# A change to a kernel

A Trainium2 kernel in raw Bass. Each change is traced through the code before it is run; then its result is given, and at the end why.

## The inputs

From the reference program:

~~~python
kernel_name = 'mk_gps_d1_gnn_r8_4760b7'
~~~

The reference program's inputs, by name, type and shape:

~~~text
x: float32 [6250, 256]
src: int32 [206250]
dst: int32 [206250]
L0_gnn_W: float32 [256, 256]
L0_gnn_b: float32 [256]
L0_gnn_a_src: float32 [4, 64]
L0_gnn_a_dst: float32 [4, 64]
L0_mix_Wqkv: float32 [768, 256]
L0_mix_ln1_g: float32 [256]
L0_mix_ln1_b: float32 [256]
L0_mix_W1: float32 [256, 256]
L0_mix_b1: float32 [256]
L0_mix_W2: float32 [256, 256]
L0_mix_b2: float32 [256]
L0_mix_ln2_g: float32 [256]
L0_mix_ln2_b: float32 [256]
L0_ffn_sW1: float32 [256, 256]
L0_ffn_sb1: float32 [256]
L0_ffn_sW2: float32 [256, 128]
L0_ffn_sb2: float32 [128]
L0_ffn_sW3: float32 [128, 256]
L0_ffn_sb3: float32 [256]
L0_ffn_eW1: float32 [4, 256, 128]
L0_ffn_eb1: float32 [4, 128]
L0_ffn_eW2: float32 [4, 128, 64]
L0_ffn_eb2: float32 [4, 64]
L0_ffn_eW3: float32 [4, 64, 256]
L0_ffn_eb3: float32 [4, 256]
L0_ffn_gW: float32 [256, 4]
L0_ffn_gb: float32 [4]
~~~

## The kernel

This version passes the check below. Parts that the changes do not touch are left out, as marked.

~~~python
import numpy as np
import concourse.bass as bass
from concourse import mybir
from contextlib import ExitStack
F32, BF16, I32, U16 = mybir.dt.float32, mybir.dt.bfloat16, mybir.dt.int32, mybir.dt.uint16
ALU = mybir.AluOpType
ACT = mybir.ActivationFunctionType
AX = mybir.AxisListType
ds = bass.ds
P = 128
N, C, H = 6250, 256, 4
HD = C // H
E_ALL = 206250
NB = -(-N // P)
TAIL = N - (NB - 1) * P
# ... lines 16 to 21 stand in the diff
TE_LAST = E_ALL - (P - 1) * TE
SUB = 31
SUBS = (16, 15)
FIRST_UNITS, PART_UNITS = 2, 10
# ... lines 26 to 28 left out
GR = G * P
GROUPS = 4
LOTS = 6
IT_MAX = -(-((E_ALL + NB * (GR - 1)) // GR) // (LOTS * GROUPS)) + 2 * ITERS
NG = (IT_MAX * LOTS + 4) * GROUPS
BLK_COLS = -(-NG // P)
# ... lines 35 to 38 left out
TINY_SUM, BOUND_GAP, LOWER_BY, MAX_SWEEPS = 1e-20, 46.0, 40.0, 16000
# ... lines 40 to 42 left out
SH1, SH2, EH1, EH2, NE = 256, 128, 128, 64, 4
# ... lines 44 to 47 left out
def wait_freed(engine, semaphore, count):
    if not (isinstance(count, int) and count == 0):
        engine.wait_ge(semaphore, count)
# ... lines 51 to 54 left out
def stage_sort_and_mix(nc, A, sh):
    ctx = ExitStack()
    with ctx:
        sb = lambda name, shape, dt=F32: ctx.enter_context(nc.sbuf_tensor(name, shape, dt))
        sem = lambda name: ctx.enter_context(nc.semaphore(name))
# ... lines 60 to 67 left out
        at = [0]
        def carve(words):
            at[0] += words
            return spare[:, at[0] - words:at[0]]
        src_i = carve(TE).bitcast(I32)
        dst_i = carve(TE).bitcast(I32)
        int_tmp = carve(TE).bitcast(I32)
        bucket = carve(TE // 2).bitcast(BF16)
        hit = [carve(TE // 2).bitcast(BF16) for i in range(2)]
# ... lines 77 to 83 stand in the diff
        grp_i = sb("grp_i", [P, NBK], I32)
        grp_end = sb("grp_end", [P, NBK])
        base = sb("base", [P, NBK])
        carry = sb("carry", [P, NBK])
        grp_no = sb("grp_no", [P, BLK_COLS])
        grp_blk = sb("grp_blk", [P, BLK_COLS])
        grp_blk_i = sb("grp_blk_i", [P, BLK_COLS], I32)
        it_cmp = sb("it_cmp", [P, ITERS, IT_MAX])
        it_end = sb("it_end", [P, ITERS + 1])
        it_least = sb("it_least", [P, ITERS])
        before = sb("before", [P, P])
# ... lines 95 to 103 left out
        b_row = sb("b_row", [1, C + 2 * H])
        g_w = sb("g_w", [P, 2, C + 2 * H])
        b1_col = sb("b1_col", [P, 2])
        b2_row = sb("b2_row", [1, C])
# ... lines 108 to 113 stand in the diff
        std = sb("std", [P, BATCH])
        inv = sb("inv", [P, BATCH])
        xT = sb("xT", [P, 2, W4])
        wh = sb("wh", [P, BATCH, C + 2 * H])
# ... lines 118 to 121 left out
        q_min = sb("q_min", [P, 2, W4])
        qT = sb("qT", [P, 2, W4])
# ... lines 124 to 126 left out
        (s_pads_set, s_src, s_dst, s_x, s_xtail, s_w, s_misc, s_fill, s_filled, s_const) = map(sem, (
            "s_pads_set", "s_src", "s_dst", "s_x", "s_xtail", "s_w", "s_misc", "s_fill", "s_filled", "s_const"))
# ... lines 129 to 131 left out
        (s_var, s_std, s_xn, s_tr, s_xT, s_g, s_wh, s_tab, s_kv, s_kmin, s_kexp, s_vc, s_kk, s_acc, s_nd) = map(sem, (
            "s_var", "s_std", "s_xn", "s_tr", "s_xT", "s_g", "s_wh", "s_tab", "s_kv", "s_kmin", "s_kexp", "s_vc",
            "s_kk", "s_acc", "s_nd"))
        (s_bd, s_tr2, s_xT2, s_q, s_qmin, s_qexp, s_qT, s_t, s_var2, s_std2, s_x1, s_tr3, s_xT3, s_h, s_h1, s_y2,
# ... lines 136 to 142 left out
        def _(sp):
# ... lines 144 to 148 left out
            sp.dma_start(w_nat[:, 0:6, :], A["L0_mix_Wqkv"].rearrange("(a p) c -> p a c", p=P)).then_inc(s_w, 16)
            for i, name in enumerate(("L0_gnn_W", "L0_mix_W1", "L0_mix_W2")):
                sp.dma_start(w_nat[:, 6 + 2 * i:8 + 2 * i, :],
                             A[name].rearrange("(a p) c -> p a c", p=P)).then_inc(s_w, 16)
            for i, name in enumerate(("L0_gnn_a_dst", "L0_gnn_a_src")):
                for h in range(H):
                    sp.dma_start(a_mat[HD * (h % 2):HD * (h % 2) + HD, h // 2, H * i + h:H * i + h + 1],
                                 A[name][h, :].rearrange("(d a) -> d a", a=1)).then_inc(s_misc, 16)
            sp.dma_start(b_row[:, 0:C], A["L0_gnn_b"].rearrange("(a c) -> a c", a=1)).then_inc(s_misc, 16)
            sp.dma_start(b2_row[:, :], A["L0_mix_b2"].rearrange("(a c) -> a c", a=1)).then_inc(s_misc, 16)
            for dst, name in ((b_col, "L0_gnn_b"), (b1_col, "L0_mix_b1")):
                for a in range(2):
                    sp.dma_start(dst[:, a:a + 1],
                                 A[name][a * P:(a + 1) * P].rearrange("(p a) -> p a", a=1)).then_inc(s_misc, 16)
            for i, name in enumerate(("ln1_g", "ln1_b", "ln2_g", "ln2_b")):
                sp.dma_start(ln[:, i, :], A["L0_mix_" + name].partition_broadcast(P)).then_inc(s_misc, 16)
            sp.dma_start(x[:, 0:NB - 1, :],
                         A["x"][0:(NB - 1) * P, :].rearrange("(b p) c -> p b c", p=P)).then_inc(s_x, 16)
            sp.dma_start(x[0:TAIL, NB - 1, :], A["x"][(NB - 1) * P:N, :]).then_inc(s_x, 16)
            sp.dma_start(sh["table"][NO_TARGET:NO_TARGET + 1, :],
                         x[0:1, NB:NB + 2, :].rearrange("p b c -> p (b c)")[:, 0:TB]).then_inc(s_zero_row, 16)
# ... lines 170 to 173 left out
            def columns(it):
                first = 0
                for half, n in enumerate(SUBS):
                    wait_freed(sp, s_scat[half], it * (16 * n))
                    sp.dma_start(stage_pos[half][:, :], pos[:, ds(it * SUB + first, n)]).then_inc(s_staged[half], 16)
# ... lines 179 to 184 left out
            sp.dma_start(sh["blk_dram"].rearrange("(p r) -> p r", r=BLK_COLS), grp_blk_i[:, :]).then_inc(s_blkd, 16)
# ... lines 186 to 198 left out
            def step(ins):
                done[0] += 1
                ins.then_inc(s_pool, 1)
                pool.wait_ge(s_pool, done[0])
# ... lines 203 to 230 left out
        def _(dve):
            v = nc.vector
            done = [0]
            def step(ins):
                done[0] += 1
                ins.then_inc(s_dve, 1)
                dve.wait_ge(s_dve, done[0])
            last_t = slice(TE_LAST, TE)
            v.memset(src_i[96:P, last_t], NB * P).then_inc(s_pads_set, 1)
            v.memset(dst_i[96:P, last_t], 0).then_inc(s_pads_set, 1)
            v.memset(a_mat[:, :, :], 0.0).then_inc(s_pads_set, 1)
            v.memset(x[:, NB - 1:NBP, :], 0.0).then_inc(s_pads_set, 1)
# ... lines 243 to 246 left out
            with dve.Fori(0, NBK // BUCKETS_A_TURN) as turn:
                for i in range(BUCKETS_A_TURN):
                    b = turn * BUCKETS_A_TURN + i
                    if i >= 2:
                        dve.wait_ge(s_counts, b - 1)
                    v.tensor_scalar(hit[i % 2], bucket, iota_row[:, ds(b, 1)], 0.0, ALU.is_equal, ALU.add,
                                    accum_out=counts[:, ds(b, 1)]).then_inc(s_counts, 1)
                dve.wait_ge(s_counts, (turn + 1) * BUCKETS_A_TURN)
# ... lines 255 to 257 left out
            step(v.tensor_copy(payload[:, :, 0], dst_i))
            dve.wait_ge(s_base, 1)
            step(v.tensor_scalar(totals[:, :], banks[7][:, 0:NBK], float(GR - 1), None, ALU.add))
            step(v.tensor_copy(grp_i[:, :], totals[:, :]))
# ... lines 262 to 267 stand in the diff
            step(v.tensor_scalar(carry[:, :], base[:, :], -1.0, None, ALU.add))
            def part_places(first, width, number):
                def counted(ins):
                    done[0] += 1
                    ins.then_inc(s_dve, 1)
                with dve.Fori(0, NBK // BUCKETS_A_TURN) as turn:
                    done[0] = 0
                    dve.sem_clear(s_dve)
                    for pair in range(BUCKETS_A_TURN // 2):
                        buckets = [turn * BUCKETS_A_TURN + 2 * pair + i for i in range(2)]
                        so_far = 8 * pair
                        for i, b in enumerate(buckets):
                            if pair:
                                dve.wait_ge(s_dve, so_far - (0 if i else 3))
                            counted(v.tensor_scalar(hit[i][:, 0:width], bucket[:, ds(first, width)],
                                                    iota_row[:, ds(b, 1)], None, ALU.is_equal))
                        for i, b in enumerate(buckets):
                            dve.wait_ge(s_dve, so_far + 1 + i)
                            counted(v.tensor_tensor_scan(running[i][:, 0:width], hit[i][:, 0:width],
                                                         hit[i][:, 0:width], carry[:, ds(b, 1)],
                                                         ALU.add, ALU.bypass))
# ... lines 289 to 291 left out
                        counted(v.tensor_copy(carry[:, ds(buckets[0], 1)], running[0][:, width - 1:width]))
                        dve.wait_ge(s_dve, so_far + 4)
                        counted(v.tensor_copy(carry[:, ds(buckets[1], 1)], running[1][:, width - 1:width]))
                        dve.wait_ge(s_dve, so_far + 5)
                        counted(v.copy_predicated(places[:, 0:width], hit[1][:, 0:width].bitcast(U16),
                                                  running[1][:, 0:width]))
                    dve.wait_ge(s_dve, done[0])
                v.tensor_copy(pos[:, ds(first, width)], places[:, 0:width]).then_inc(s_pos, 1)
                dve.wait_ge(s_pos, number)
# ... lines 301 to 321 stand in the diff
            with dve.Fori(0, PARTS) as part:
                part_places(part * PART + FIRST_UNITS * SUB, PART, part + 2)
            done[0] = 0
# ... lines 325 to 328 left out
            step(v.memset(valid[:, NB - 1:NBP], 0.0))
            step(v.tensor_copy(valid[:, NB - 1:NB], tail_rows[:, :]))
# ... lines 331 to 333 left out
            dve.wait_ge(s_x, 32)
            dve.wait_ge(s_filled, 32)
            def one_turn(it):
                done[0] = 0
                dve.sem_clear(s_dve)
                for u in range(BATCH):
                    v.bn_stats(stats[:, u, :], x[:, ds(it * BATCH + u, 1), :].rearrange("p a c -> p (a c)"))\
# ... lines 341 to 347 left out
                v.tensor_scalar(inv[:, :], mv[:, :, 1], EPS_LN, None, ALU.add).then_inc(s_var, 1)
                dve.wait_ge(s_std, it + 1)
# ... lines 350 to 357 left out
                for u in range(BATCH):
# ... lines 359 to 362 left out
                    v.tensor_copy(vv[:, u % 2, :, P:P + 1],
                                  valid[:, ds(it * BATCH + u, 1)].unsqueeze(1).broadcast_to([P, 2, 1])).then_inc(s_nd, 1)
# ... lines 365 to 377 left out
            def one_turn(it):
                done[0] = 0
                dve.sem_clear(s_dve)
                def norm(count, gamma):
# ... lines 382 to 389 left out
                    v.tensor_scalar(inv[:, :], mv[:, :, 1], EPS_LN, None, ALU.add).then_inc(s_var2, 1)
                    dve.wait_ge(s_std2, it * 2 + count)
# ... lines 392 to 398 left out
                v.tensor_copy(y[:, :, :], xn[:, ds(it * BATCH, BATCH), :]).then_inc(s_xc, 1)
# ... lines 400 to 435 left out
        def _(act):
# ... lines 437 to 446 left out
            def one_turn(it):
                act.wait_ge(s_var, it + 1)
                s.activation(std[:, :], inv[:, :], ACT.Sqrt).then_inc(s_std, 1)
                act.wait_ge(s_tr, it + 1)
                for k in range(2):
                    last = s.copy(xT[:, k, :], banks[k][:, :])
                last.then_inc(s_xT, 1)
                for u in range(BATCH):
# ... lines 455 to 461 left out
                    s.activation(k_exp[:, u % 2, :], k_min[:, u % 2, :], ACT.Exp).then_inc(s_kexp, 1)
# ... lines 463 to 472 left out
            def one_turn(it):
# ... lines 474 to 477 left out
                for m in range(2):
                    act.wait_ge(s_qmin, it * 2 + m + 1)
                    s.activation(q_min[:, m, :], q_min[:, m, :], ACT.Exp).then_inc(s_qexp, 1)
                act.wait_ge(s_var2, it * 2 + 1)
                s.activation(std[:, :], inv[:, :], ACT.Sqrt).then_inc(s_std2, 1)
# ... lines 483 to 486 left out
                for m in range(2):
                    act.wait_ge(s_h, it * 2 + m + 1)
                    s.activation(qT[:, m, :], banks[2 + m][:, :], ACT.Gelu, bias=b1_col[:, m:m + 1]).then_inc(s_h1, 1)
                act.wait_ge(s_var2, it * 2 + 2)
                s.activation(std[:, :], inv[:, :], ACT.Sqrt).then_inc(s_std2, 1)
                if not isinstance(it, int):
                    mixed_out(it - 1)
            def mixed_out(it):
                act.wait_ge(s_mixed, it + 1)
                act.wait_ge(s_gwc, 1)
                act.dma_start(sh["mixed"][ds(it * W4, W4), :].rearrange("(b p) c -> p b c", p=P),
                              x[:, ds(it * BATCH, BATCH), :]).then_inc(s_mout, 16)
            first_and_rest(act, ITERS, one_turn)
            mixed_out(ITERS - 1)
            act.wait_ge(s_mout, 16 * ITERS)
            act.wait_ge(s_tab, 16 * ITERS)
        @block.tensor
        def _(pe):
# ... lines 505 to 523 left out
            t.matmul(banks[7][:, 64:64 + NBK], before[:, :], counts[:, :], start=True, stop=True).then_inc(s_base, 1)
            pe.wait_ge(s_gwc, 1)
            pe.wait_ge(s_kv0, 1)
            def one_turn(it):
# ... lines 528 to 531 left out
                last.then_inc(s_tr, 1)
                pe.wait_ge(s_xT, it + 1)
# ... lines 534 to 555 left out
            def one_turn(it):
# ... lines 557 to 585 left out
                pe.wait_ge(s_h1, it * 2 + 2)
# ... lines 587 to 593 left out
def stage_edges_and_feed_forward(nc, A, sh):
# ... lines 595 to 597 left out
    with ctx:
        sb = lambda name, shape, dt=F32: ctx.enter_context(nc.sbuf_tensor(name, shape, dt))
        sem = lambda name: ctx.enter_context(nc.semaphore(name))
        sems = lambda name, n: [sem(f"{name}{i}") for i in range(n)]
        banks = [ctx.enter_context(nc.psum_tensor(f"bank2_{i}", [P, 512], F32)) for i in range(8)]
        t8, ad, blk, bounds = sh["t8"], sh["ad"], sh["blk"], sh["bounds"]
# ... lines 604 to 628 left out
        s_col, s_gath, s_sel, s_mul = (sems(n, LOTS) for n in ("s_col", "s_gath", "s_sel", "s_mul"))
        s_row, s_as, s_d, s_p, s_main = (sems(n, 2) for n in ("s_row", "s_as", "s_d", "s_p", "s_main"))
# ... lines 631 to 642 left out
        lower = sb("lower", [P, NE, NE])
        recip = sb("recip", [P, BATCH, H])
        stats, mv = sb("stats3", [P, BATCH, 6]), sb("mv3", [P, BATCH, 2])
        std, inv = sb("std3", [P, BATCH]), sb("inv3", [P, BATCH])
        x = sb("x_batch", [P, BATCH, C])
        xf = sb("xf", [P, BATCH, C])
        xo = xf
        xT = sb("xT3", [P, 2, W4])
        top = sb("top", [P, BATCH])
        gate = sb("gate", [P, BATCH, NE])
        gate_e = sb("gate_e", [P, BATCH, NE])
        cmp = sb("cmp", [P, BATCH, NE, NE])
        cmp2 = sb("cmp2", [P, BATCH, NE, NE])
        wgt = sb("wgt", [P, BATCH, NE])
        wT = sb("wT3", [NE + 1, W4])
        h2, he1, he2 = sb("h2", [P, W4]), sb("he1", [P, NE, W4]), sb("he2", [P, 2, W4])
        h1 = he2
        (s_w, s_xin, s_var, s_std, s_xf, s_tr, s_xT, s_lg, s_lgs, s_ex, s_ga, s_ga2, s_wg, s_wt, s_wT) = map(sem, (
            "f_w", "f_xin", "f_var", "f_std", "f_xf", "f_tr", "f_xT", "f_lg", "f_lgs", "f_ex", "f_ga", "f_ga2",
            "f_wg", "f_wt", "f_wT"))
        (s_p1, s_h1, s_p2, s_h2, s_q1, s_he1, s_q2, s_he2, s_wb, s_hw, s_o, s_x, s_out) = map(sem, (
            "f_p1", "f_h1", "f_p2", "f_h2", "f_q1", "f_he1", "f_q2", "f_he2", "f_wb", "f_hw", "f_o", "f_x", "f_out"))
        s_pool, s_set, s_ff, s_bn = sem("f_pool"), sem("f_set"), sem("f_dve"), sem("f_bn")
        bank_nodes, bank_scores, bank_sums, f0, f1, f2, f3 = (
# ... lines 667 to 680 stand in the diff
            engine.sem_clear(semaphore)
        def collect(engine, group):
            with engine.Fori(0, engine.value_load(plan[0:1, 1:2], min_val=1, max_val=NG)) as g:
                group(g)
        def sweeps(engine, group, end_sweep=None):
            count = engine.value_load(plan[0:1, 0:1], min_val=1, max_val=MAX_SWEEPS)
            groups = engine.value_load(plan[0:1, 1:2], min_val=1, max_val=NG)
            with engine.Fori(0, count) as sweep:
                with engine.Fori(0, groups) as g:
# ... lines 690 to 692 left out
        def all_segments(engine, lot, piece):
            def bound(k, before_last=0):
                return engine.value_load(bounds[0:1, ds(k, 1)], min_val=2, max_val=IT_MAX - 1 - before_last)
            for l in range(LOTS):
                lot(0, l, lambda slot: None)
# ... lines 698 to 717 stand in the diff
                wait_freed(sp, s_gath[l], it * (16 * TILES))
                wait_freed(sp, s_sel[l], it)
                sp.dma_start(col[l][:, :, :, :],
                             sh["list"][ds((it * LOTS + l) * (TILES * P), TILES * P), :]
                             .rearrange("(g p k) w -> p g (k w)", g=GROUPS, p=P)).then_inc(s_col[l], 16)
            def group_column(g, signal):
                sp.dma_start(sweep_col[:, :, :], sh["list"][ds(g * GR, GR), :]
                             .rearrange("(p k) w -> p (k w)", p=P)).then_inc(signal, 16)
            def edge_scores(g):
                return sh["edge_scores"][ds(g * GR, GR), :].rearrange("(p k) h -> p k h", p=P)
# ... lines 728 to 736 left out
            for l in range(LOTS):
# ... lines 738 to 761 left out
            end = sp.value_load(bounds[0:1, ITERS:ITERS + 1], min_val=2, max_val=IT_MAX - 1)
# ... lines 763 to 768 left out
        def _(pool):
# ... lines 770 to 796 left out
            g.affine_select(out=expert_rows[:, :], in_=expert_rows[:, :], compare_op=ALU.is_ge, fill=0.0, base=0,
                            pattern=[[1, NE * EH2]], channel_multiplier=-EH2).then_inc(s_pool, 1)
            pool.wait_ge(s_pool, 2)
            g.affine_select(out=expert_rows[:, :], in_=expert_rows[:, :], compare_op=ALU.is_gt, fill=0.0, base=EH2,
                            pattern=[[-1, NE * EH2]], channel_multiplier=EH2).then_inc(s_set, 1)
            g.memset(lower[:, :, :], 1.0).then_inc(s_pool, 1)
            pool.wait_ge(s_pool, 3)
            g.affine_select(out=lower[:, :, :], in_=lower[:, :, :], compare_op=ALU.is_gt, fill=0.0, base=0,
                            pattern=[[1, NE], [-1, NE]], channel_multiplier=0).then_inc(s_set, 1)
            end = pool.value_load(bounds[0:1, ITERS:ITERS + 1], min_val=2, max_val=IT_MAX - 1)
# ... lines 807 to 813 left out
        def _(pe):
            t = nc.tensor
            def spread(it, l, q):
                pe.wait_ge(s_row[l % 2], 16 * (it * (LOTS // 2) + l // 2) + 16)
                wait_freed(pe, s_dist, (it * LOTS + l) * 2 + q)
# ... lines 819 to 821 left out
            def by_node(it, l):
                wait_freed(pe, s_d[(l + 1) % 2], it * (LOTS // 2) + (l + 1) // 2)
                pe.wait_ge(s_ot, (it * LOTS + l) * 2 + 2)
                for g, b in enumerate(blocks_of(mybir.EngineType.PE, it, l)):
                    for k in range(G):
                        tile = g * G + k
                        last = t.matmul(bank_scores[:, 8 * tile:8 * tile + 8], onehot_t[:, l % 2, tile, :],
                                        t8[:, ds(b, 1), :].rearrange("p a w -> p (a w)"), start=True, stop=True)
                last.then_inc(s_as[l % 2], 1)
            def sums(it, l, groups):
                for g in groups:
                    pe.wait_ge(s_mul[l], it * GROUPS + g + 1)
                    wait_freed(pe, s_sum[(g + 2) % GROUPS], it * LOTS + l + g // 2)
# ... lines 835 to 838 left out
            def lot(it, l, piece):
                spread(*after(it, l, 3), 0)
                sums(it, l, (0, 1))
                spread(*after(it, l, 3), 1)
                sums(it, l, (2, 3))
                piece(2 * l)
                by_node(*after(it, l, 2))
                piece(2 * l + 1)
            def dense(bank, pairs, signal):
                for i, (left, right) in enumerate(pairs):
                    last = t.matmul(bank, left, right, start=i == 0, stop=i == len(pairs) - 1)
                last.then_inc(signal, 1)
            def first_layer(bank, e, it):
# ... lines 852 to 859 stand in the diff
                last.then_inc(s_q2, 1)
            def output(u, experts):
                us, bank = slice(P * u, P * u + P), out_banks[u]
                if not experts:
                    t.matmul(bank[:, 0:C], h2[:, us], sW3[:, :], start=True, stop=False)
                    t.matmul(bank[:, 0:C], wT[:, us], bias3[:, :], start=False, stop=False)
                else:
# ... lines 867 to 883 stand in the diff
                                                           (ones_row[:, :], gb[:, :]))):
                            last = t.matmul(f2[:, NE * u:NE * u + NE], left, right, start=i == 0, stop=i == 2)
                    last.then_inc(s_lg, 1)
                    for m in range(2):
# ... lines 888 to 919 stand in the diff
                        output(u, False)
                elif slot == 11:
                    for u in range(2, blocks):
                        output(u, True)
            def sweep_products(g):
# ... lines 925 to 929 left out
                block_of = pe.value_load(blk[0:1, ds(g, 1)], min_val=0, max_val=NB - 1)
                for k in range(G):
                    last = t.matmul(bank_scores[:, 8 * k:8 * k + 8], onehot_t[:, 0, k, :],
                                    t8[:, ds(block_of, 1), :].rearrange("p a w -> p (a w)"), start=True, stop=True)
# ... lines 934 to 952 left out
        def _(act):
            s = nc.scalar
            def load_row(it, l):
                act.dma_start(row[l % 2][:, :, :], sh["list"][ds((it * LOTS + l) * (TILES * P), TILES * P), :]
                              .rearrange("(a e) w -> a e w", a=1)).then_inc(s_row[l % 2], 16)
            def transposed(it, l):
                n, m = it * LOTS + l, it * (LOTS // 2) + l // 2
# ... lines 960 to 967 left out
            def weights(it, l):
                m = it * (LOTS // 2) + l // 2
                act.wait_ge(s_d[l % 2], m + 1)
                wait_freed(act, s_main[l % 2], m * GROUPS)
                s.activation(weighted[:, l % 2, :, C:TB], e[:, l % 2, :, :], ACT.Exp).then_inc(s_p[l % 2], 1)
            def lot(it, l, piece):
                transposed(*after(it, l, 3))
                piece(2 * l)
                weights(*after(it, l, 2))
                piece(2 * l + 1)
            def load_x(k):
                act.dma_start(x[:, :, :], sh["mixed"][ds(k * W4, W4), :].rearrange("(b p) c -> p b c", p=P))\
                    .then_inc(s_xin, 16)
# ... lines 981 to 1028 stand in the diff
            load_row(0, 0)
            load_row(0, 1)
            act.wait_ge(s_plan, 1)
            sweeps(act, sweep_weights)
            act.wait_ge(s_ready, 1)
            for l in range(2):
                transposed(0, l)
# ... lines 1036 to 1048 stand in the diff
            v = nc.vector
            done = [0]
            def step(ins):
                done[0] += 1
                ins.then_inc(s_dve, 1)
                dve.wait_ge(s_dve, done[0])
# ... lines 1055 to 1057 left out
            step(v.tensor_scalar(node_sum[:, :, :], ad[:, :, :], -1.0, None, ALU.mult))
            v.tensor_reduce(ad_max[:, 0:H], ad[:, 0:NB, :].rearrange("p b h -> p h b"), AX.X, ALU.max)\
                .then_inc(s_max, 1)
            v.tensor_reduce(ad_max[:, H:2 * H], node_sum[:, 0:NB, :].rearrange("p b h -> p h b"), AX.X, ALU.max)\
                .then_inc(s_max, 1)
            dve.wait_ge(s_top, 1)
            step(v.tensor_tensor(t8[:, :, H:2 * H], t8[:, :, 0:H],
                                 ad_top[:, 0:H].unsqueeze(1).broadcast_to([P, NBP, H]), ALU.add))
            step(v.scalar_tensor_tensor(t8[:, :, H:2 * H], t8[:, :, H:2 * H], SLOPE, t8[:, :, H:2 * H],
                                        ALU.mult, ALU.max))
            step(v.tensor_tensor(spread_of[:, :], ad_top[:, 0:H], ad_top[:, H:2 * H], ALU.add))
            step(v.tensor_reduce(plan_f[:, 0:1], spread_of[:, :], AX.X, ALU.max))
            step(v.tensor_scalar(too_wide[:, :], plan_f[:, 0:1], BOUND_GAP, None, ALU.is_gt))
# ... lines 1071 to 1080 left out
            def sweep_group(g):
# ... lines 1082 to 1100 left out
                v.memset(top[:, :], 0.0).then_inc(w_used, 1)
# ... lines 1102 to 1110 left out
            def weigh(it, l):
# ... lines 1112 to 1115 left out
                v.tensor_tensor(onehot[:, i, :, :], iota_row[:, :].unsqueeze(1).broadcast_to([P, TILES, P]),
                                within.broadcast_to([P, TILES, P]), ALU.is_equal).then_inc(s_sel[l], 1)
# ... lines 1118 to 1125 left out
            def product(it, l, g):
                i, tiles = l % 2, slice(g * G, g * G + G)
                dve.wait_ge(s_p[i], it * (LOTS // 2) + l // 2 + 1)
                v.tensor_tensor(weighted[:, i, tiles, 0:C].rearrange("p k (a d) -> p k a d", d=HD),
                                gathered[:, l, tiles, 0:C].rearrange("p k (a d) -> p k a d", d=HD),
                                weighted[:, i, tiles, C:TB].unsqueeze(3).broadcast_to([P, G, H, HD]),
                                ALU.mult).then_inc(s_mul[l], 1)
            def add(it, l, g, block):
                if g:
                    dve.wait_ge(s_sum[g - 1], it * LOTS + l + 1)
                dve.wait_ge(s_main[l % 2], (it * (LOTS // 2) + l // 2) * GROUPS + g + 1)
                dve.wait_ge(s_ready, 1)
                place = acc[:, ds(block, 1), :].rearrange("p a c -> p (a c)")
                v.tensor_tensor(place, place, bank_sums[g % 2][:, 0:TB], ALU.add).then_inc(s_sum[g], 1)
            def lot(it, l, piece):
                blocks = blocks_of(mybir.EngineType.DVE, it, l)
                for half in range(2):
                    for g in (2 * half, 2 * half + 1):
                        add(it, l, g, blocks[g])
                        product(*after(it, l, 1), g)
                    if half:
                        dve.wait_ge(s_sum[GROUPS - 1], it * LOTS + l + 1)
                        weigh(*after(it, l, 2))
# ... lines 1149 to 1154 stand in the diff
                    ff_done[0] = 0
# ... lines 1156 to 1172 stand in the diff
                elif slot == 2:
                    for u in range(2, n):
                        v.bn_stats(stats[:, u, :], x[:, u, :]).then_inc(s_bn, 1)
                    dve.wait_ge(s_bn, n)
                    for u in range(n):
                        v.bn_aggr(mv[:, u, :], stats[:, u, :]).then_inc(s_bn, 1)
# ... lines 1179 to 1185 stand in the diff
                    for u in range(n):
                        last = v.tensor_scalar(xf[:, u, :], x[:, u, :], mv[:, u, 0:1], inv[:, u:u + 1],
# ... lines 1188 to 1206 stand in the diff
                    step(v.tensor_tensor(cmp2[:, :, :, :], cmp2[:, :, :, :],
                                         lower[:, :, :].unsqueeze(1).broadcast_to([P, BATCH, NE, NE]), ALU.mult))
# ... lines 1209 to 1215 stand in the diff
                    step(v.reciprocal(top[:, :], top[:, :]))
                    v.tensor_tensor(wgt[:, :, :], wgt[:, :, :], top[:, :].unsqueeze(2).broadcast_to([P, BATCH, NE]),
# ... lines 1218 to 1230 stand in the diff
                product(0, 0, g)
            weigh(0, 1)
            dve.wait_ge(s_set, 2)
            all_segments(dve, lot, piece)
LOADS3 = 9 + 3 * NE + 4
PIECES = 2 * LOTS
FF_STEPS = 16
def graph_layer(nc, A):
    ctx = ExitStack()
    with ctx:
        sb = lambda name, shape, dt=F32: ctx.enter_context(nc.sbuf_tensor(name, shape, dt))
        sh = {
            "ident": sb("ident", [P, P]), "iota_row": sb("iota_row", [P, P]), "ones_row": sb("ones_row", [1, P]),
            "node_col": sb("node_col", [P, 1]),
            "t8": sb("t8", [P, NBP, 2 * H]), "ad": sb("ad", [P, NBP, H]), "blk": sb("blk", [1, P * BLK_COLS], I32), "bounds": sb("bounds", [1, ITERS + 1], I32),
# ... lines 1246 to 1249 left out
            "blk_dram": nc.dram_tensor("blk_dram", (P * BLK_COLS,), I32, kind="Internal").ap(),
# ... lines 1251 to 1271 left out
~~~

## The check

Each version is built for the chip and then run in the instruction-level simulator with its race detector on. The run must end, and the outputs must be finite and agree with the reference within bounds. A version can fail by a data race, a semaphore race, a deadlock, NaN or inf, wrong values, a read of memory that it has not written, or a refusal by the build. The simulator fills memory that was never written with NaN and refuses most reads of bytes that still belong to an earlier tile. The race detector takes semaphore waits and drains, with what follows from them, as order. Queue order serves between TensorE's matmuls and transposes, except in the row-tile case below; on another engine it does not order a compute instruction's write after an earlier compute instruction's read, whatever the distance. It also counts as data races, when nothing orders them, two engines on one PSUM bank and 32-partition quadrant, reads included; two matmuls from different row tiles of one tiling mode into one bank and quadrant; and two Pool instructions in which different Q7 cores both read or both write the same 16 partitions, the cores being counted from each operand's start partition. A wait on an engine's compute instruction covers its earlier compute instructions. Most reads of SBUF or PSUM bytes last written under another tensor's name are refused, padding included.

## Change 1, to the kernel above

~~~diff
--- before.py
+++ after.py
@@ -16,6 +16,7 @@
 BATCH = 4
 NBP = -(-NB // BATCH) * BATCH
 ITERS = NBP // BATCH
+TAIL_BATCH, LAST_BATCH = ITERS - 1, ITERS - 2
 W4 = BATCH * P
 NBK = NB + 1
 TE = -(-E_ALL // P)
@@ -77,7 +78,7 @@
         running = [carve(PART).bitcast(I32) for i in range(2)]
         places = carve(PART).bitcast(I32)
         pad_rows = carve(2 * (LIST // (2 * P))).rearrange("p (r w) -> p r w", w=2)
-        grp_cmp = carve(BLK_COLS * NB)
+        grp_cmp = carve(BLK_COLS * (NB - 1))
         assert at[0] <= NBP * C
         counts = sb("counts", [P, NBK])
         totals = sb("totals", [P, NBK])
@@ -108,6 +109,7 @@
         ln = sb("ln", [P, 4, C])
         valid = sb("valid", [P, NBP])
         tail_rows = sb("tail_rows", [P, 1])
+        tail_groups = sb("tail_groups", [P, 1])
         kv_bd = sb("kv_bd", [P, 2, KVC])
         stats = sb("stats", [P, BATCH, 6])
         mv = sb("mv", [P, BATCH, 2])
@@ -262,6 +264,9 @@
             step(v.tensor_scalar(grp_i[:, :], grp_i[:, :], GR.bit_length() - 1, None, ALU.logical_shift_right))
             step(v.tensor_copy(totals[:, :], grp_i[:, :]))
             step(v.tensor_tensor_scan(grp_end[:, :], totals[:, :], totals[:, :], 0.0, ALU.add, ALU.bypass))
+            step(v.tensor_copy(tail_groups[:, :], totals[:, NB - 1:NB]))
+            step(v.tensor_scalar(grp_end[:, 0:NB - 1], grp_end[:, 0:NB - 1], tail_groups[:, 0:1], None, ALU.add))
+            step(v.tensor_copy(grp_end[:, NB - 1:NB], tail_groups[:, :]))
             step(v.tensor_tensor(totals[:, :], grp_end[:, :], totals[:, :], ALU.subtract))
             step(v.memset(totals[:, NB:NBK], float(NG)))
             step(v.scalar_tensor_tensor(base[:, :], totals[:, :], float(GR), banks[7][:, 64:64 + NBK], ALU.mult, ALU.add))
@@ -301,21 +306,23 @@
             part_places(0, FIRST_UNITS * SUB, 1)
             done[0] = 0
             dve.sem_clear(s_dve)
-            ge = grp_cmp.rearrange("p (r b) -> p r b", b=NB)
-            step(v.tensor_tensor(ge, grp_no[:, :].unsqueeze(2).broadcast_to([P, BLK_COLS, NB]),
-                                 grp_end[:, 0:NB].unsqueeze(1).broadcast_to([P, BLK_COLS, NB]), ALU.is_ge))
+            ge = grp_cmp.rearrange("p (r b) -> p r b", b=NB - 1)
+            step(v.tensor_tensor(ge, grp_no[:, :].unsqueeze(2).broadcast_to([P, BLK_COLS, NB - 1]),
+                                 grp_end[:, 0:NB - 1].unsqueeze(1).broadcast_to([P, BLK_COLS, NB - 1]), ALU.is_ge))
             step(v.tensor_reduce(grp_blk[:, :], ge, AX.X, ALU.add))
-            step(v.tensor_scalar(grp_blk[:, :], grp_blk[:, :], float(NB - 1), None, ALU.min))
+            step(v.tensor_scalar(grp_no[:, :], grp_no[:, :], tail_groups[:, 0:1], None, ALU.is_lt))
+            step(v.tensor_scalar(grp_no[:, :], grp_no[:, :], float(NB - 1), None, ALU.mult))
+            step(v.tensor_tensor(grp_blk[:, :], grp_blk[:, :], grp_no[:, :], ALU.add))
             v.tensor_copy(grp_blk_i[:, :], grp_blk[:, :]).then_inc(s_blk, 1)
             for k in range(ITERS):
-                last_block = min(BATCH * k + BATCH, NB) - 1
+                last_block = BATCH * k - 1 if k else NB - 1
                 last = v.tensor_scalar(it_cmp[:, k, :], iota_row[:, 0:IT_MAX], float(LOTS * GROUPS),
                                        grp_end[:, last_block:last_block + 1], ALU.mult, ALU.is_lt)
             step(last)
             step(v.memset(it_end[:, 0:1], 1.0))
             step(v.tensor_reduce(it_end[:, 1:ITERS + 1], it_cmp[:, :, :], AX.X, ALU.add))
             step(v.memset(it_least[:, :], 2.0))
-            step(v.memset(it_least[:, ITERS - 1:ITERS], 1.0))
+            step(v.memset(it_least[:, 1:2], 1.0))
             step(v.tensor_tensor_scan(it_cmp[:, :, 0], it_least[:, :], it_end[:, 1:ITERS + 1], 0.0, ALU.add, ALU.max))
             step(v.tensor_copy(it_end[:, 1:ITERS + 1], it_cmp[:, :, 0]))
             step(v.tensor_copy(sh["bounds"][:, :], it_end[0:1, :]))
@@ -667,14 +674,18 @@
             banks[0], banks[1], banks[2:4], banks[4], banks[5], banks[6], banks[7])
         out_banks = (f1, f2, f0, f3)
         block = ctx.enter_context(nc.Block())
-        def blocks_in(it):
-            return NB - it * BATCH if isinstance(it, int) and it == ITERS - 1 else BATCH
+        def is_tail(batch):
+            return isinstance(batch, int) and batch == TAIL_BATCH
+        def blocks_in(batch):
+            return 1 if is_tail(batch) else BATCH
+        def turn_of(batch):
+            return (0, 0) if is_tail(batch) else (batch + 1, batch * BATCH + 1)
         def after(it, l, lots):
             return it + (l + lots) // LOTS, (l + lots) % LOTS
         def blocks_of(engine, it, l):
             _, values = nc.values_load_multi_w_load_instructions(
                 blk[0:1, ds((it * LOTS + l) * GROUPS, GROUPS)], engines=[engine], min_val=0, max_val=NB - 1,
-                skip_runtime_bounds_check_because="stage 1 clamps the blocks to NB - 1")
+                skip_runtime_bounds_check_because="a count of NB - 1 blocks at the most")
             return values
         def take(engine, semaphore, count):
             engine.wait_ge(semaphore, count)
@@ -698,20 +709,20 @@
             with engine.Fori(1, bound(1)) as it:
                 for l in range(LOTS):
                     lot(it, l, lambda slot: None)
-            with engine.Fori(0, ITERS - 2) as k:
-                begin, end = bound(k + 1, 2), bound(k + 2)
+            for slot in range(PIECES):
+                piece(slot, TAIL_BATCH)
+            with engine.Fori(bound(1), bound(2)) as it:
+                for l in range(LOTS):
+                    lot(it, l, lambda slot: None)
+            with engine.Fori(0, LAST_BATCH) as k:
+                begin, end = bound(k + 2, 2), bound(k + 3)
                 for l in range(LOTS):
                     lot(begin, l, lambda slot: piece(slot, k))
                 with engine.Fori(engine.snap(begin + 1), end) as it:
                     for l in range(LOTS):
                         lot(it, l, lambda slot: None)
             for slot in range(PIECES):
-                piece(slot, ITERS - 2)
-            with engine.Fori(bound(ITERS - 1), bound(ITERS)) as it:
-                for l in range(LOTS):
-                    lot(it, l, lambda slot: None)
-            for slot in range(PIECES):
-                piece(slot, ITERS - 1)
+                piece(slot, LAST_BATCH)
         @block.sync
         def _(sp):
             def column(it, l):
@@ -852,8 +863,9 @@
                 w = P * blocks_in(it)
                 dense(bank[:, 0:w], [(eW1[:, e, k, :], xT[:, k, 0:w]) for k in range(2)], s_q1)
             def second_layer(bank, a, it):
+                turn, before = turn_of(it)
                 w = P * blocks_in(it)
-                pe.wait_ge(s_he1, it * NE + 2 * a + 2)
+                pe.wait_ge(s_he1, turn * NE + 2 * a + 2)
                 for e in range(2 * a, 2 * a + 2):
                     last = t.matmul(bank[64 * (e % 2):64 * (e % 2) + 64, 0:w], eW2[:, e, :], he1[:, e, 0:w],
                                     start=True, stop=True)
@@ -867,17 +879,18 @@
                     t.matmul(bank[:, 0:C], he2[:, 0, us], eW3[:, 0, :], start=False, stop=False)
                     t.matmul(bank[:, 0:C], he2[:, 1, us], eW3[:, 1, :], start=False, stop=True).then_inc(s_o, 1)
             def piece(slot, it):
+                turn, before = turn_of(it)
                 blocks = blocks_in(it)
                 w = P * blocks
                 if slot == 3:
-                    pe.wait_ge(s_xf, it + 1)
-                    wait_freed(pe, s_x, it * BATCH)
+                    pe.wait_ge(s_xf, turn + 1)
+                    wait_freed(pe, s_x, before)
                     for k in range(2):
                         for u in range(blocks):
                             last = t.transpose((f0, f1)[k][:, P * u:P * u + P], xf[:, u, P * k:P * k + P], ident[:, :])
                     last.then_inc(s_tr, 1)
                 elif slot == 4:
-                    pe.wait_ge(s_xT, it + 1)
+                    pe.wait_ge(s_xT, turn + 1)
                     for u in range(blocks):
                         us = slice(P * u, P * u + P)
                         for i, (left, right) in enumerate(((xT[:, 0, us], gW[:, 0, :]), (xT[:, 1, us], gW[:, 1, :]),
@@ -888,32 +901,32 @@
                         dense((f0, f1)[m][:, 0:w], [(sW1[:, k, P * m:P * m + P], xT[:, k, 0:w]) for k in range(2)], s_p1)
                 elif slot == 5:
                     first_layer(f3, 0, it)
-                    pe.wait_ge(s_lgs, it + 1)
+                    pe.wait_ge(s_lgs, turn + 1)
                     first_layer(f2, 1, it)
                 elif slot == 6:
-                    pe.wait_ge(s_h1, it * 2 + 2)
+                    pe.wait_ge(s_h1, turn * 2 + 2)
                     dense(f0[:, 0:w], [(sW2[:, k, :], h1[:, k, 0:w]) for k in range(2)], s_p2)
                     first_layer(f1, 2, it)
                 elif slot == 7:
-                    pe.wait_ge(s_he1, it * NE + 1)
+                    pe.wait_ge(s_he1, turn * NE + 1)
                     first_layer(f3, 3, it)
                     second_layer(f2, 0, it)
                 elif slot == 8:
-                    pe.wait_ge(s_h2, it + 1)
-                    pe.wait_ge(s_wg, it + 1)
+                    pe.wait_ge(s_h2, turn + 1)
+                    pe.wait_ge(s_wg, turn + 1)
                     for u in range(blocks):
                         last = t.transpose(f0[0:NE, P * u:P * u + P], wgt[:, u, :], ident[:, :])
                     last.then_inc(s_wt, 1)
                     second_layer(f1, 1, it)
                 elif slot == 9:
-                    pe.wait_ge(s_wT, it + 1)
+                    pe.wait_ge(s_wT, turn + 1)
                     for a in range(2):
                         dense((f0, f3)[a][:, 0:w], [(expert_rows[:, P * a:P * a + P], wT[:, 0:w])], s_wb)
-                    pe.wait_ge(s_he2, it * 2 + 2)
+                    pe.wait_ge(s_he2, turn * 2 + 2)
                     for u in range(min(blocks, 2)):
                         output(u, False)
                 elif slot == 10:
-                    pe.wait_ge(s_hw, it * 2 + 2)
+                    pe.wait_ge(s_hw, turn * 2 + 2)
                     for u in range(min(blocks, 2)):
                         output(u, True)
                     for u in range(2, blocks):
@@ -981,48 +994,59 @@
             def hidden(out, bank, bias, signal):
                 s.activation(out, bank, ACT.Relu, bias=bias).then_inc(signal, 1)
             def expert(e, bank, it):
-                act.wait_ge(s_q1, it * NE + e + 1)
+                turn, before = turn_of(it)
+                act.wait_ge(s_q1, turn * NE + e + 1)
                 w = P * blocks_in(it)
                 hidden(he1[:, e, 0:w], bank[:, 0:w], eb1[:, e:e + 1], s_he1)
             def piece(slot, it):
+                turn, before = turn_of(it)
                 w = P * blocks_in(it)
-                if slot == 2:
-                    act.wait_ge(s_var, it + 1)
+                if slot == 0 and isinstance(it, int) and it == LAST_BATCH:
+                    end = act.value_load(bounds[0:1, ITERS:ITERS + 1], min_val=2, max_val=IT_MAX - 1)
+                    for i in range(2):
+                        act.wait_ge(s_row[i], end * (16 * (LOTS // 2)) + (48 - 16 * i))
+                elif slot == 2:
+                    act.wait_ge(s_var, turn + 1)
                     s.activation(std[:, :], inv[:, :], ACT.Sqrt).then_inc(s_std, 1)
                 elif slot == 3:
-                    act.wait_ge(s_tr, it + 1)
+                    act.wait_ge(s_tr, turn + 1)
                     s.copy(xT[:, 0, 0:w], f0[:, 0:w])
                     s.copy(xT[:, 1, 0:w], f1[:, 0:w]).then_inc(s_xT, 1)
                 elif slot == 4:
                     for m in range(2):
-                        act.wait_ge(s_p1, it * 2 + m + 1)
+                        act.wait_ge(s_p1, turn * 2 + m + 1)
                         hidden(h1[:, m, 0:w], (f0, f1)[m][:, 0:w], sb1[:, m:m + 1], s_h1)
                 elif slot == 5:
                     expert(0, f3, it)
                     expert(1, f2, it)
-                    act.wait_ge(s_lgs, it + 1)
+                    act.wait_ge(s_lgs, turn + 1)
                     s.activation(gate_e[:, :, :], gate[:, :, :], ACT.Exp).then_inc(s_ex, 1)
                 elif slot == 6:
-                    act.wait_ge(s_ga, it + 1)
+                    act.wait_ge(s_ga, turn + 1)
                     s.activation(gate_e[:, :, :], gate[:, :, :], ACT.Exp).then_inc(s_ga2, 1)
-                    act.wait_ge(s_p2, it + 1)
+                    act.wait_ge(s_p2, turn + 1)
                     hidden(h2[:, 0:w], f0[:, 0:w], sb2[:, 0:1], s_h2)
                     expert(2, f1, it)
                 elif slot == 7:
                     expert(3, f3, it)
-                    act.wait_ge(s_q2, it * 2 + 1)
+                    act.wait_ge(s_q2, turn * 2 + 1)
                     hidden(he2[:, 0, 0:w], f2[:, 0:w], eb2[:, 0:1], s_he2)
                 elif slot == 8:
-                    act.wait_ge(s_wt, it + 1)
+                    act.wait_ge(s_wt, turn + 1)
                     s.copy(wT[0:NE, 0:w], f0[0:NE, 0:w]).then_inc(s_wT, 1)
-                    act.wait_ge(s_q2, it * 2 + 2)
+                    act.wait_ge(s_q2, turn * 2 + 2)
                     hidden(he2[:, 1, 0:w], f1[:, 0:w], eb2[:, 1:2], s_he2)
-                elif slot == PIECES - 1 and not (isinstance(it, int) and it == ITERS - 1):
-                    act.wait_ge(s_x, it * BATCH + BATCH)
+                elif slot == PIECES - 1:
+                    act.wait_ge(s_x, before + blocks_in(it))
                     act.wait_ge(s_ready, 1)
-                    act.dma_start(A["out"][ds(it * W4, W4), :].rearrange("(b p) c -> p b c", p=P), xo[:, :, :])\
-                        .then_inc(s_out, 16)
-                    load_x(it + 1)
+                    if is_tail(it):
+                        act.dma_start(A["out"][(NB - 1) * P:N, :], xo[0:TAIL, 0, :]).then_inc(s_out, 16)
+                        load_x(0)
+                    else:
+                        act.dma_start(A["out"][ds(it * W4, W4), :].rearrange("(b p) c -> p b c", p=P), xo[:, :, :])\
+                            .then_inc(s_out, 16)
+                        if not isinstance(it, int):
+                            load_x(it + 1)
             def sweep_weights(g):
                 take(act, w_e, 1)
                 s.activation(weighted[:, 0, 0:G, C:TB], e[:, 0, 0:G, :], ACT.Exp).then_inc(w_exp, 1)
@@ -1036,13 +1060,8 @@
                 weights(0, l)
             transposed(0, 2)
             act.wait_ge(s_w, 16 * LOADS3)
-            load_x(0)
+            load_x(TAIL_BATCH)
             all_segments(act, lot, piece)
-            end = act.value_load(bounds[0:1, ITERS:ITERS + 1], min_val=2, max_val=IT_MAX - 1)
-            for i in range(2):
-                act.wait_ge(s_row[i], end * (16 * (LOTS // 2)) + (48 - 16 * i))
-            act.wait_ge(s_x, NB)
-            act.dma_start(A["out"][(NB - 1) * P:N, :], xo[0:TAIL, 0, :]).then_inc(s_out, 16)
             act.wait_ge(s_out, 16 * ITERS)
         @block.vector
         def _(dve):
@@ -1149,6 +1168,7 @@
                     piece(2 * l + half)
             ff_done = [0]
             def piece(slot, it):
+                turn, before = turn_of(it)
                 n = blocks_in(it)
                 w = P * n
                 if slot == 0:
@@ -1156,17 +1176,17 @@
                 def step(ins):
                     ff_done[0] += 1
                     ins.then_inc(s_ff, 1)
-                    dve.wait_ge(s_ff, it * FF_STEPS + ff_done[0])
+                    dve.wait_ge(s_ff, turn * FF_STEPS + ff_done[0])
                 if slot == 0:
                     part = acc[:, ds(it * BATCH, n), :]
-                    wait_freed(dve, s_out, 16 * it)
+                    wait_freed(dve, s_out, 16 * turn)
                     step(v.tensor_scalar(recip[:, 0:n, :], part[:, :, C:TB], 1e-37, None, ALU.max))
                     step(v.reciprocal(recip[:, 0:n, :], recip[:, 0:n, :]))
                     step(v.tensor_tensor(xf[:, 0:n, :].rearrange("p b (a d) -> p b a d", d=HD),
                                          part[:, :, 0:C].rearrange("p b (a d) -> p b a d", d=HD),
                                          recip[:, 0:n, :].unsqueeze(3).broadcast_to([P, n, H, HD]), ALU.mult))
                 elif slot == 1:
-                    dve.wait_ge(s_xin, 16 * it + 16)
+                    dve.wait_ge(s_xin, 16 * turn + 16)
                     step(v.tensor_tensor(x[:, 0:n, :], x[:, 0:n, :], xf[:, 0:n, :], ALU.add))
                     for u in range(min(n, 2)):
                         v.bn_stats(stats[:, u, :], x[:, u, :]).then_inc(s_bn, 1)
@@ -1179,7 +1199,7 @@
                     dve.wait_ge(s_bn, 2 * n)
                     v.tensor_scalar(inv[:, 0:n], mv[:, 0:n, 1], EPS_LN, None, ALU.add).then_inc(s_var, 1)
                 elif slot == 3:
-                    dve.wait_ge(s_std, it + 1)
+                    dve.wait_ge(s_std, turn + 1)
                     reciprocal = v.reciprocal(inv[:, :], std[:, :])
                     dve.sem_clear(s_bn)
                     step(reciprocal)
@@ -1188,19 +1208,19 @@
                                                ALU.subtract, ALU.mult)
                     last.then_inc(s_xf, 1)
                 elif slot == 5:
-                    dve.wait_ge(s_lg, it + 1)
+                    dve.wait_ge(s_lg, turn + 1)
                     logits = f2[:, 0:n * NE].rearrange("p (u e) -> p u e", e=NE)
                     step(v.tensor_reduce(top[:, 0:n], logits, AX.X, ALU.max))
                     v.tensor_tensor(gate[:, 0:n, :], logits, top[:, 0:n].unsqueeze(2).broadcast_to([P, n, NE]),
                                     ALU.subtract).then_inc(s_lgs, 1)
                 elif slot == 6:
-                    dve.wait_ge(s_ex, it + 1)
+                    dve.wait_ge(s_ex, turn + 1)
                     step(v.tensor_reduce(top[:, :], gate_e[:, :, :], AX.X, ALU.add))
                     step(v.reciprocal(top[:, :], top[:, :]))
                     v.tensor_tensor(gate[:, :, :], gate_e[:, :, :], top[:, :].unsqueeze(2).broadcast_to([P, BATCH, NE]),
                                     ALU.mult).then_inc(s_ga, 1)
                 elif slot == 7:
-                    dve.wait_ge(s_ga, it + 1)
+                    dve.wait_ge(s_ga, turn + 1)
                     mine = gate[:, :, :].unsqueeze(3).broadcast_to([P, BATCH, NE, NE])
                     others = gate[:, :, :].unsqueeze(2).broadcast_to([P, BATCH, NE, NE])
                     step(v.tensor_tensor(cmp2[:, :, :, :], others, mine, ALU.is_equal))
@@ -1209,7 +1229,7 @@
                     step(v.tensor_tensor(cmp[:, :, :, :], others, mine, ALU.is_gt))
                     step(v.tensor_tensor(cmp[:, :, :, :], cmp[:, :, :, :], cmp2[:, :, :, :], ALU.add))
                     step(v.tensor_reduce(wgt[:, :, :], cmp[:, :, :, :], AX.X, ALU.add))
-                    dve.wait_ge(s_ga2, it + 1)
+                    dve.wait_ge(s_ga2, turn + 1)
                     step(v.scalar_tensor_tensor(wgt[:, :, :], wgt[:, :, :], 1.5, gate_e[:, :, :],
                                                 ALU.is_lt, ALU.mult))
                     step(v.tensor_reduce(top[:, :], wgt[:, :, :], AX.X, ALU.add))
@@ -1218,13 +1238,13 @@
                                     ALU.mult).then_inc(s_wg, 1)
                 elif slot == 9:
                     for a in range(2):
-                        dve.wait_ge(s_he2, it * 2 + a + 1)
-                        dve.wait_ge(s_wb, it * 2 + a + 1)
+                        dve.wait_ge(s_he2, turn * 2 + a + 1)
+                        dve.wait_ge(s_wb, turn * 2 + a + 1)
                         v.tensor_tensor(he2[:, a, 0:w], he2[:, a, 0:w], (f0, f3)[a][:, 0:w], ALU.mult).then_inc(s_hw, 1)
                 elif slot == PIECES - 1:
                     assert ff_done[0] == FF_STEPS
                     for u in range(n):
-                        dve.wait_ge(s_o, it * BATCH + u + 1)
+                        dve.wait_ge(s_o, before + u + 1)
                         v.tensor_tensor(xo[:, u, :], x[:, u, :], out_banks[u][:, 0:C], ALU.add).then_inc(s_x, 1)
             weigh(0, 0)
             for g in range(GROUPS):
~~~

### Trace

1. The diff, hunk by hunk.
 - Constants: TAIL_BATCH = 12 and LAST_BATCH = 11 (NB = 49, TAIL = 106, NBP = 52, ITERS = 13).
 - `grp_cmp` shrinks to BLK_COLS * 48.
 - New SBUF tensor `tail_groups` [P, 1].
 - Three DVE steps rotate `grp_end`, so that block 48 comes first.
 - `grp_blk` is computed over 48 blocks plus an is_lt term. The it_cmp order and the position of the 1.0 in `it_least` change.
 - `blocks_in` is rewritten; `turn_of` and `is_tail` are new.
 - `all_segments`: the tail piece runs first, then batches 0 to 11.
 - PE, ACT and DVE pieces: waits use `turn` and `before` in place of `it`.
 - ACT: the final tail store moves into the piece, the s_row waits move to slot 0 of LAST_BATCH, and the first load becomes `load_x(TAIL_BATCH)`.

2. Rotation of `grp_end`. After the scan, grp_end[b] is the inclusive prefix. `tail_groups` copies totals[48] = T. Columns 0..47 gain T, and column 48 becomes T. Then `totals = grp_end - totals` gives start 0 for block 48, start T for block 0, and start T + prefix for the others. Column 49 is overwritten with NG. Each operation sits in `step`, which waits on s_dve. The [P, 1] scalar is fp32 SBUF, a legal pointer scalar, written one step earlier. These starts are consistent.

3. `grp_blk`. Does each group map to its block? For group number g < T all of grp_end[0:48] are >= T, so the count is 0, and is_lt times 48 gives 48. For g in block b's range the count is b. Past the end the count is 48. The maximum is 48 = NB - 1, so `max_val=NB - 1` holds without the min. `grp_no` is overwritten only after the `ge` step completed. The mapping closes.

4. Bounds. it_cmp row 0 uses grp_end[48], row 1 uses column 3, and row 12 uses column 47. So it_end[1] ends the tail, it_end[2] ends batch 0, and it_end[13] ends batch 11. Minimum advances: 2 for the first, 1 for index 1 (`it_least[:, 1:2]`), 2 for the rest. In `all_segments`, Fori(1, bound(1)) needs bound(1) >= 2; Fori(bound(1), bound(2)) needs one trip; the k loop runs lot(begin) and then Fori(begin + 1, end), needing two. For k = 0: begin = bound(2), end = bound(3), piece batch 0. For k = 10: begin = bound(12), end = bound(13). Piece 11 follows. Batch k is complete at bound(k + 2), so its acc is summed before its piece. Extra advances total at most 2 + 1 + 22 = 25, inside IT_MAX - 1 with 2 * ITERS = 26.

5. Counters for turns. Tail: (0, 0). k = 0: (1, 1). k = 10: (11, 41). LAST_BATCH: (12, 45). DVE `s_o` waits: the tail raises s_o to 1 and batch 0 waits for 2..5, matching before + u + 1. ACT waits s_x >= 1 after the tail and 49 after batch 11 (45 + 4). s_ff: each piece makes 16 steps, so turn * 16 is right. For n = 1, s_bn reaches 1 after slot 1 (`range(min(n, 2))`), slot 2 waits for 1, one bn_aggr brings 2, and 2 * n = 2 passes. No cycle appears among these waits.

6. Loads and stores. ACT loads mixed rows 6144..6655 first, the same rows that the old k = 11 prefetch loaded. The tail store is followed by `load_x(0)`, after s_x >= 1, so DVE has finished reading x. DVE overwrites xf in the next slot 0 only after `wait_freed(dve, s_out, 16 * turn)`, 16 for batch 0. LAST_BATCH loads nothing further. Thirteen stores give s_out = 16 * ITERS, which the end waits for. Later padding groups may add into acc block 48 after the tail piece read it; those reads are covered by slot 0's `step` waits, so order exists.

7. Partial columns. The tail is now the first piece, with n = 1. Which operations of the piece still act on all four columns? Slot 2 on DVE writes `inv[:, 0:n]`, hence only column 0 of `inv3`. ACT then runs `s.activation(std[:, :], inv[:, :], ACT.Sqrt)` over [P, 4]. In the old order twelve full batches had written columns 1..3 before the tail read them. Now nothing printed has: the next writer, `v.reciprocal(inv[:, :], std[:, :])`, comes after this read and itself depends on it.

8. Could another writer of inv3 exist earlier? The tensor is made inside `stage_edges_and_feed_forward` by `sb("inv3", [P, BATCH])`. The `inv` of stage 1 is another tensor whose context has ended. The printed stage 2 DVE preamble, sweep and lots name t8, ad_max, plan_f, `top` and the edge tensors; `v.memset(top[:, :], 0.0)` clears only `top`. The diff adds no memset of inv. Lines 1055 to 1057, 1071 to 1080 and 770 to 796 are left out, so an initialiser there cannot be excluded, but the earlier order had no need of one.

9. The same pattern occurs a second time. Slot 5 writes `gate[:, 0:n, :]`, and ACT then executes `s.activation(gate_e[:, :, :], gate[:, :, :], ACT.Exp)`, reading gate blocks 1..3, which nothing printed wrote. After that, slot 6 reduces all of gate_e, and slot 7 compares all of gate. The slot 2 read comes first in piece order.

10. What does such a read give? The bytes of inv3 columns 1..3 either were never written, holding the NaN fill, or were last written by a stage 1 tensor that had the same SBUF addresses. Either way the read is of memory without valid contents under that name. The values would not reach the real outputs: xf, xT, wT and the output use u = 0 and width 128 only, so a wrong final number is not the symptom. The illegal read itself precedes any output.

11. Other widths. he1, he2, h1, h2 and wT are used as 0:w with w = 128, and PE reads only block 0 of wgt and xf, so those are fully written. acc and recip are sliced 0:n. x is loaded for all four blocks. PSUM logits are read as f2[:, 0:n * NE]. None of these adds a fault.

12. Weighing. The scheduling arithmetic, rotation and counters hold. The certain item, unless hidden lines initialise inv and gate, is the full-width Sqrt on `inv` in the first piece, columns 1..3 unwritten, met before the like reads of gate. The forecast is a refused read of unwritten or foreign memory, with NaN on the way as the nearest alternative.

Verdict before the run: it reads memory that it has not written, or goes out of bounds (chance of passing: 12 in 100).

### Result

The version read memory that it had not written, or went out of bounds.

~~~text
RuntimeError: Attempt to read data for sbuf tensor inv3 (id: 109) accessed memory that's potentially conflicting with
  - wh (line 59, 
~~~

## Trying a fix

Steps 7 and 9 found this: the refused `inv3` read (id 109), over bytes of stage 1's `wh`, is ACT's four-column `Sqrt` in the one-block tail piece. The message is cut after "line 59". A repair must limit inv, std, gate and all derived operations to the blocks present.

~~~diff
--- before.py
+++ after.py
@@ -1001,5 +1001,6 @@
             def piece(slot, it):
                 turn, before = turn_of(it)
-                w = P * blocks_in(it)
+                n = blocks_in(it)
+                w = P * n
                 if slot == 0 and isinstance(it, int) and it == LAST_BATCH:
                     end = act.value_load(bounds[0:1, ITERS:ITERS + 1], min_val=2, max_val=IT_MAX - 1)
@@ -1008,5 +1009,5 @@
                 elif slot == 2:
                     act.wait_ge(s_var, turn + 1)
-                    s.activation(std[:, :], inv[:, :], ACT.Sqrt).then_inc(s_std, 1)
+                    s.activation(std[:, 0:n], inv[:, 0:n], ACT.Sqrt).then_inc(s_std, 1)
                 elif slot == 3:
                     act.wait_ge(s_tr, turn + 1)
@@ -1021,8 +1022,8 @@
                     expert(1, f2, it)
                     act.wait_ge(s_lgs, turn + 1)
-                    s.activation(gate_e[:, :, :], gate[:, :, :], ACT.Exp).then_inc(s_ex, 1)
+                    s.activation(gate_e[:, 0:n, :], gate[:, 0:n, :], ACT.Exp).then_inc(s_ex, 1)
                 elif slot == 6:
                     act.wait_ge(s_ga, turn + 1)
-                    s.activation(gate_e[:, :, :], gate[:, :, :], ACT.Exp).then_inc(s_ga2, 1)
+                    s.activation(gate_e[:, 0:n, :], gate[:, 0:n, :], ACT.Exp).then_inc(s_ga2, 1)
                     act.wait_ge(s_p2, turn + 1)
                     hidden(h2[:, 0:w], f0[:, 0:w], sb2[:, 0:1], s_h2)
@@ -1201,5 +1202,5 @@
                 elif slot == 3:
                     dve.wait_ge(s_std, turn + 1)
-                    reciprocal = v.reciprocal(inv[:, :], std[:, :])
+                    reciprocal = v.reciprocal(inv[:, 0:n], std[:, 0:n])
                     dve.sem_clear(s_bn)
                     step(reciprocal)
@@ -1216,24 +1217,24 @@
                 elif slot == 6:
                     dve.wait_ge(s_ex, turn + 1)
-                    step(v.tensor_reduce(top[:, :], gate_e[:, :, :], AX.X, ALU.add))
-                    step(v.reciprocal(top[:, :], top[:, :]))
-                    v.tensor_tensor(gate[:, :, :], gate_e[:, :, :], top[:, :].unsqueeze(2).broadcast_to([P, BATCH, NE]),
+                    step(v.tensor_reduce(top[:, 0:n], gate_e[:, 0:n, :], AX.X, ALU.add))
+                    step(v.reciprocal(top[:, 0:n], top[:, 0:n]))
+                    v.tensor_tensor(gate[:, 0:n, :], gate_e[:, 0:n, :], top[:, 0:n].unsqueeze(2).broadcast_to([P, n, NE]),
                                     ALU.mult).then_inc(s_ga, 1)
                 elif slot == 7:
                     dve.wait_ge(s_ga, turn + 1)
-                    mine = gate[:, :, :].unsqueeze(3).broadcast_to([P, BATCH, NE, NE])
-                    others = gate[:, :, :].unsqueeze(2).broadcast_to([P, BATCH, NE, NE])
-                    step(v.tensor_tensor(cmp2[:, :, :, :], others, mine, ALU.is_equal))
-                    step(v.tensor_tensor(cmp2[:, :, :, :], cmp2[:, :, :, :],
-                                         lower[:, :, :].unsqueeze(1).broadcast_to([P, BATCH, NE, NE]), ALU.mult))
-                    step(v.tensor_tensor(cmp[:, :, :, :], others, mine, ALU.is_gt))
-                    step(v.tensor_tensor(cmp[:, :, :, :], cmp[:, :, :, :], cmp2[:, :, :, :], ALU.add))
-                    step(v.tensor_reduce(wgt[:, :, :], cmp[:, :, :, :], AX.X, ALU.add))
+                    mine = gate[:, 0:n, :].unsqueeze(3).broadcast_to([P, n, NE, NE])
+                    others = gate[:, 0:n, :].unsqueeze(2).broadcast_to([P, n, NE, NE])
+                    step(v.tensor_tensor(cmp2[:, 0:n, :, :], others, mine, ALU.is_equal))
+                    step(v.tensor_tensor(cmp2[:, 0:n, :, :], cmp2[:, 0:n, :, :],
+                                         lower[:, :, :].unsqueeze(1).broadcast_to([P, n, NE, NE]), ALU.mult))
+                    step(v.tensor_tensor(cmp[:, 0:n, :, :], others, mine, ALU.is_gt))
+                    step(v.tensor_tensor(cmp[:, 0:n, :, :], cmp[:, 0:n, :, :], cmp2[:, 0:n, :, :], ALU.add))
+                    step(v.tensor_reduce(wgt[:, 0:n, :], cmp[:, 0:n, :, :], AX.X, ALU.add))
                     dve.wait_ge(s_ga2, turn + 1)
-                    step(v.scalar_tensor_tensor(wgt[:, :, :], wgt[:, :, :], 1.5, gate_e[:, :, :],
+                    step(v.scalar_tensor_tensor(wgt[:, 0:n, :], wgt[:, 0:n, :], 1.5, gate_e[:, 0:n, :],
                                                 ALU.is_lt, ALU.mult))
-                    step(v.tensor_reduce(top[:, :], wgt[:, :, :], AX.X, ALU.add))
-                    step(v.reciprocal(top[:, :], top[:, :]))
-                    v.tensor_tensor(wgt[:, :, :], wgt[:, :, :], top[:, :].unsqueeze(2).broadcast_to([P, BATCH, NE]),
+                    step(v.tensor_reduce(top[:, 0:n], wgt[:, 0:n, :], AX.X, ALU.add))
+                    step(v.reciprocal(top[:, 0:n], top[:, 0:n]))
+                    v.tensor_tensor(wgt[:, 0:n, :], wgt[:, 0:n, :], top[:, 0:n].unsqueeze(2).broadcast_to([P, n, NE]),
                                     ALU.mult).then_inc(s_wg, 1)
                 elif slot == 9:
~~~

Every operand from `inv` through `wgt` now covers only the blocks its producer wrote: one for the tail, four otherwise. No instruction or semaphore increment is added or removed, so the 16 steps a piece remain, and no space is added. The one-block broadcasts resemble those already used for `recip` and the logits. What remains is a fault hidden behind the refusal, in the new order of pieces or the regrouped bounds; the printed counts close, so a pass is likely. Chance of passing: 85 in 100.

The patched version passed the check.

The pass confirms that the patch removes the refused `inv3` read and that the patched version has no fault that the check finds; the patched version was not run on a chip. The blocks left out of the tail piece never reached an output, so the patch changes no output and only quiets the check. The `gate` edits were not run alone, so their need is not proven by a run. Nothing of the change or of its overlap is given up. A repair need not limit these operations, as the try said it must: writing `inv` and `gate` in full once before the first piece, with a finite positive value for `inv`, would be another place to mend, though it was not run.

## Why change 1 failed

The rule that decides the case comes from the check: most reads of SBUF or PSUM, this `Sqrt` among them, need bytes last written under the same tensor's name, whether or not the result is used. Before the change, batch `ITERS - 1` ran last, after twelve four-block batches had filled columns 1 to 3 of `inv` and the later blocks of `gate`.

On a chip only the checker objects: Sqrt, Exp and the gating work on each block separately, the tail uses u = 0 alone, and batch 0 rewrites all four blocks before using them.

The trace in hindsight. The forecast was right, and steps 7 and 8 decided it. Recounted: `FF_STEPS` is 3 + 1 + 1 + 1 + 2 + 8 = 16; the minimum advances are 2 + 1 + 22 = 25; `s_x` ends at 45 + 4 = 49. Step 8 left lines 1055 to 1057, 1071 to 1080 and 770 to 796 open; the message settles that none initialised all of `inv3`, and it bears out the foreign-bytes branch of step 10. The failing run ended before the `gate` read of step 9; the patched version slices that read to `0:n` as well. Its pass also bears out the rotation, bounds and counters of steps 2 to 5.

To carry over. When a change moves a partial batch from last to first, check every full-width read of a scratch tensor whose writer is sliced to the batch's size, since earlier full batches no longer fill the remaining columns.
